# A change to a kernel

A Trainium2 kernel in raw Bass. Each change is traced through the code before it is run; then its result is given, and at the end why.

## The reference

~~~python
import numpy as np
import jax
import jax.numpy as jnp
def _softmax(x, axis=-1):
    return jax.nn.softmax(x, axis=axis)
def _gelu(x):
    return jax.nn.gelu(x, approximate=True)
def _silu(x):
    return jax.nn.silu(x)
def _sigmoid(x):
    return jax.nn.sigmoid(x)
def _layernorm(x, axis=-1, eps=1e-05):
    m = jnp.mean(x, axis=axis, keepdims=True)
    v = jnp.var(x, axis=axis, keepdims=True)
    return (x - m) / jnp.sqrt(v + eps)
def _scatter_add(tgt, idx, src, axis=0):
    return tgt.at[idx].add(src)
def _segment_sum(src, seg, n):
    return jax.ops.segment_sum(src, seg, n)
kernel_name = 'mk_cond_resid_d1_seqx_r2_4806c4'
def setup_inputs(seed: int=0):
    np.random.seed(seed)
    _w = jnp.asarray
    def _rec_inputs():
        import jax
        import jax.numpy as jnp
        _rk = jax.random.key(seed)
        x = 0.000341 + 1 * jax.random.normal(jax.random.fold_in(_rk, 1), (4, 1024, 512), jnp.float32)
        _lenS = 1024 - jax.random.randint(jax.random.fold_in(_rk, 7), (4,), 0, max(1, 1024 // 4) + 1, jnp.int32)
        _lenS2 = 1024 - jax.random.randint(jax.random.fold_in(_rk, 8), (4,), 0, max(1, 1024 // 4) + 1, jnp.int32)
        cond_512 = -0.003599 + 1.01223 * jax.random.normal(jax.random.fold_in(_rk, 11), (4, 256), jnp.float32)
        return (x, cond_512)
    x, cond_512 = _rec_inputs()
    def _L0_cond_setup():
        import jax, jax.numpy as jnp
        import numpy as np
        B, L, D = (8, 1024, 512)
        key = jax.random.key(seed)
        k0, k1, k2, k3 = jax.random.split(key, 4)
        hidden0 = jax.random.normal(k0, (B, D // 2), dtype=jnp.float32)
        hidden1 = jax.random.normal(k1, (B, D // 2), dtype=jnp.float32)
        x = jax.random.normal(k2, (B, L, D), dtype=jnp.float32)
        W = jax.random.normal(k3, (3 * D, D), dtype=jnp.float32) * (1.0 / np.sqrt(3 * D))
        b = jnp.zeros((D,), dtype=jnp.float32)
        return {'hidden0': hidden0, 'hidden1': hidden1, 'x': x, 'W': W, 'b': b}
    _L0_cond_all = _L0_cond_setup()
    _L0_cond_in = {k: v for k, v in _L0_cond_all.items() if k in ('W', 'b')}
    del _L0_cond_all
    return {'x': x, 'cond_512': cond_512, 'L0_cond_W': _L0_cond_in['W'], 'L0_cond_b': _L0_cond_in['b']}
def reference(x, cond_512, L0_cond_W, L0_cond_b):
    import jax
    import jax.numpy as jnp
    def _L0_cond_ref(hidden0, hidden1, x, W, b):
        import jax, jax.numpy as jnp
        import numpy as np
        B, L, D = (8, 1024, 512)
        hidden = jnp.concatenate([hidden0, hidden1], axis=-1)
        x_mean = jnp.mean(x, axis=1, keepdims=True)
        ones_L = jnp.ones((1, L, 1), dtype=x.dtype)
        fused = jnp.concatenate([x, x_mean * ones_L, hidden[:, None, :] * ones_L], axis=-1)
        relation = jax.nn.relu(jnp.einsum('bld,do->blo', fused, W) + b)
        return relation
    x = x + _L0_cond_ref(cond_512, cond_512, x, L0_cond_W, L0_cond_b)
    return x
_drawn_inputs = setup_inputs
def setup_inputs(seed=0):
    import zlib
    import numpy as np
    out = dict(_drawn_inputs(seed))
    spreads = {'L0_cond_b': (0.0, 0.1)}
    factors = {}
    for name, (base, spread) in spreads.items():
        noise = np.random.default_rng([zlib.crc32(name.encode()), seed]).standard_normal(out[name].shape)
        drawn = base * np.exp(spread * noise) if base else spread * noise
        out[name] = jnp.asarray(drawn.astype(out[name].dtype))
    for name, factor in factors.items():
        out[name] = (out[name] * factor).astype(out[name].dtype)
    return out
~~~

## The kernel

This version passes the check below. Lines that stand in the diff are not repeated here, as marked.

~~~python
from contextlib import ExitStack
import concourse.bass as bass
from concourse import mybir
F32 = mybir.dt.float32
F32R = mybir.dt.float32r
BF16 = mybir.dt.bfloat16
ALU = mybir.AluOpType
ACT = mybir.ActivationFunctionType
P = 128
Q = 32
NQ = P // Q
ORDER = (0, 2, 1, 3)
LOW, HIGH = (0, 1), (2, 3)
NL = 512
HL = NL // 2
LB = NL // Q
XT_BANKS = 2
Y_BANKS = 4
# ... lines 19 to 25 stand in the diff
    NK = D // P
    H = L // NL
    G = B * H
    CK = C // P
# ... lines 30 to 44 stand in the diff
    x_rows = x.rearrange("b (h r p) o -> (b h) p r o", h=H, p=P)
    out_rows = out.rearrange("b (h r p) o -> (b h) p r o", h=H, p=P)
# ... lines 47 to 52 stand in the diff
    def as_tiles(rows):
        return rows.rearrange("p t (j m) -> p t j m", j=NQ)
    with ExitStack() as ctx:
        def sb(name, shape, dt=F32):
            return ctx.enter_context(nc.sbuf_tensor(name, shape, dt))
        def psum(name, shape):
# ... lines 59 to 65 stand in the diff
        w2x = sb("w2x", [P, D])
        ones = sb("ones", [P, Q])
        w1h = sb("w1h", [P, NK, NK, P], F32R)
        w1l = sb("w1l", [P, NK, NK, P], F32R)
        xh = sb("xh", [P, SLOTS, NK, NL], F32R)
        xl = sb("xl", [P, SLOTS, NK, NL], F32R)
        relu_t = sb("relu_t", [P, RELU_RING, NL])
        back = sb("back", [P, BACK_RING, LB, Q])
# ... lines 74 to 87 stand in the diff
        ps_xt = psum("ps_xt", [P, XT_BANKS, NL])
# ... lines 89 to 102 stand in the diff
        mean_done, bias_summed, bias_ready = sem("mean_done"), sem("bias_summed"), sem("bias_ready")
        xt_ready, xh_ready, xl_ready = sem("xt_ready"), sem("xh_ready"), sem("xl_ready")
        y_ready, y_saved, relu_done = sem("y_ready"), sem("y_saved"), sem("relu_done")
        turned_back, added, late_added = sem("turned_back"), sem("added"), sem("late_added")
        last_x_landed = sem("last_x_landed")
        bias_stored, last_bias_landed = sem("bias_stored"), sem("last_bias_landed")
# ... lines 109 to 122 stand in the diff
        def load_w2(eng, quadrants):
# ... lines 124 to 140 stand in the diff
            load_x(sp, 1, ORDER)
            load_x(sp, 2, ORDER)
            load_w2(sp, ORDER)
# ... lines 144 to 149 stand in the diff
                load_x(sp, g, ORDER)
# ... lines 151 to 258 stand in the diff
            nc.scalar.activation(two_rows_r[:], two_rows[:], ACT.Copy).then_inc(rows_ready, 1)
            act.wait_ge(last_bias_landed, 16)
            nc.scalar.activation(last_hl[:], last_bias[:, D // 2:D], ACT.Copy).then_inc(last_hi_ready, 1)
# ... lines 262 to 283 stand in the diff
                    dve.wait_ge(added, n + 1 - BACK_RING)
                nc.vector.transpose(back[:, n % BACK_RING], relu_t[:, n % RELU_RING].rearrange("p (lb om) -> p lb om", om=Q)
# ... lines 286 to 292 stand in the diff
                    dve.wait_ge(mean_done, b)
                    dve.wait_ge(w2x_step, NK * b)
                nc.vector.tensor_tensor(bsum[:], xsum[:, H * b + 1], xsum[:, H * b + 2], ALU.add).then_inc(bsum_ready, 1)
                dve.wait_ge(bsum_ready, b + 1)
                nc.vector.tensor_scalar(w2x[:], w2[:, 0], bsum[:, 0:1], None, ALU.mult).then_inc(w2x_step, 1)
                for k in range(1, NK):
                    dve.wait_ge(w2x_step, NK * b + k)
                    nc.vector.scalar_tensor_tensor(out=w2x[:], in0=w2[:, k], scalar=bsum[:, k:k + 1], in1=w2x[:],
                                                   op0=ALU.mult, op1=ALU.add).then_inc(w2x_step, 1)
            def last_rows(step, r, y, cols):
                biased = relu_t[:, NK + r, cols]
                dve.wait_ge(y_ready, NK * LAST + step)
                nc.vector.tensor_tensor(biased, y, last_bias[:, cols], ALU.add).then_inc(last_biased, 1)
                dve.wait_ge(last_biased, step)
                nc.vector.scalar_tensor_tensor(out=last_x[:, r, cols], in0=biased, scalar=0.0, in1=last_x[:, r, cols],
# ... lines 308 to 320 stand in the diff
                    if n + 1 < end and not early:
                        turn_x(n + 1)
            nc.vector.memset(warm[:], 0.0).then_inc(warm_zeroed, 1)
            nc.vector.memset(ones[:], 1.0).then_inc(ones_set, 1)
            nc.vector.memset(two_rows[:], 0.0).then_inc(rows_zeroed, 1)
# ... lines 326 to 333 stand in the diff
            turn_and_split(pieces_to(1), pieces_to(H))
            turn_x(pieces_to(H))
            turn_and_split(pieces_to(H), pieces_to(H + 1))
            mean_terms(0)
            n_x = pieces_to(H + 1)
            turn_x(n_x)
            turn_and_split(n_x, n_x + NK)
            dve.wait_ge(const_summed, 1)
            dve.wait_ge(b_landed, 16 * NQ)
            nc.vector.tensor_tensor(const_row[:], ps_const[:, 0:P], b_row[:], ALU.add).then_inc(const_ready, 1)
            dve.wait_ge(const_ready, 1)
# ... lines 345 to 372 stand in the diff
                if r == NR - 2:
                    low = slice(P // 2, P)
                    dve.wait_ge(last_hi_ready, 1)
                    nc.vector.tensor_tensor(last_hl[low], last_bias[low, D // 2:D], last_hl[low], ALU.subtract).then_inc(last_hl_ready, 1)
                last_rows(r + 1, r, ps_y[:, r].rearrange("p (t j m) -> p j t m", t=NK, j=NQ), slice(0, D))
            last_rows(NR, NR - 1, ps_y[:, NR - 1, 0:D // 2], slice(0, D // 2))
            dve.wait_ge(y_ready, NK * LAST + NR + 1)
            rest = last_x[:, NR - 1, D // 2:D]
            nc.vector.scalar_tensor_tensor(out=rest, in0=ps_y[:, 0, 0:D // 2], scalar=0.0, in1=rest,
                                           op0=ALU.max, op1=ALU.add).then_inc(last_added, 1)
        @block.tensor
        def _(pe):
# ... lines 385 to 396 stand in the diff
                        pe.wait_ge(xl_ready, pieces_to(g) + k + 1)
                    last = product(slot, k, t)
                last.then_inc(y_ready, 1)
            def mean_bias(b):
                pe.wait_ge(w2x_step, NK * b + NK)
# ... lines 402 to 437 stand in the diff
            def const_product():
                pe.wait_ge(cond_spread, 1)
                pe.wait_ge(w3_landed, 16 * 2)
                for r in range(2):
                    for k in range(CK):
                        for j in range(NQ):
                            last = nc.tensor.matmul(ps_const[Q * j:Q * j + Q, 0:P], cond_t[:, k], w3[:, r, k, P * j:P * j + P],
# ... lines 445 to 451 stand in the diff
                    elif t == 1 and k == NK // 2:
                        const_product()
                        mean_bias(0)
                    last = product(H % SLOTS, k, t)
                last.then_inc(y_ready, 1)
# ... lines 457 to 472 stand in the diff
                nc.tensor.matmul(y, xh[:, slot, k, rows], cols_h, start=start, stop=False, skip_group_check=True)
# ... lines 474 to 480 stand in the diff
                    last = last_product(ps_y[:, r], k, r, w1h[:, k], w1l[:, k], k == 0, k == NK - 1)
# ... lines 482 to 488 stand in the diff
                if half == 1:
                    pe.wait_ge(rows_ready, 1)
                    pe.wait_ge(last_hl_ready, 1)
                    nc.tensor.matmul(y, two_rows_r[:], last_hl[:], start=True, stop=False, skip_group_check=True)
                for k in range(NK):
                    js = slice(half * NQ // 2, (half + 1) * NQ // 2)
                    cols_h = w1h[:, k].rearrange("p t (j m) -> p j t m", j=NQ)[:, js]
                    cols_l = w1l[:, k].rearrange("p t (j m) -> p j t m", j=NQ)[:, js]
                    last = last_product(y, k, NR - 1, cols_h, cols_l, k == 0 and half == 0, k == NK - 1)
                last.then_inc(y_ready, 1)
_INS = ['x', 'cond_512', 'L0_cond_W', 'L0_cond_b']
_OUTS = [((4, 1024, 512), 'float32')]
def kernel(**inputs):
    import numpy as _np
    import concourse.bacc as _bacc
    from concourse import mybir as _mybir
    from concourse.bass_utils import run_bass_kernel_spmd as _run
    nc = _bacc.Bacc("TRN2", target_bir_lowering=False, num_devices=1)
    arrays, args = {}, []
    for name in _INS:
        a = _np.ascontiguousarray(inputs[name])
        arrays[f"in_{name}_dram"] = a
        args.append(nc.dram_tensor(f"in_{name}_dram", a.shape, _mybir.dt.from_np(a.dtype), kind="ExternalInput").ap())
    for i, (shape, dtype) in enumerate(_OUTS):
        dt = _mybir.dt.from_np(_np.dtype(dtype))
        args.append(nc.dram_tensor(f"out_{i}_dram", shape, dt, kind="ExternalOutput").ap())
    build(nc, *args)
    r = _run(nc, [arrays], core_ids=[0])
    return r.results[0]["out_0_dram"]
~~~

## The check

Each version is built for the chip and then run in the instruction-level simulator with its race detector on. The run must end, and the outputs must be finite and agree with the reference within bounds. A version can fail by a data race, a semaphore race, a deadlock, NaN or inf, wrong values, a read of memory that it has not written, or a refusal by the build. The simulator fills memory that was never written with NaN and refuses most reads of bytes that still belong to an earlier tile.

## Change 1, to the kernel above

~~~diff
--- before.py
+++ after.py
@@ -19,7 +19,8 @@
 SLOTS = 4
 RELU_RING = 8
 BACK_RING = 4
-WARM = 14
+WARM = 5
+WARM_2 = 3
 def build(nc, x, cond, w, bvec, out):
     B, L, D = x.shape
     C = cond.shape[1]
@@ -30,15 +31,15 @@
     LAST = G - 1
     assert D == NK * P and D == NQ * NK * Q and H == 2 and w.shape == (3 * D, D) and 2 * C == D
     assert B == 4 and NK % XT_BANKS == 0 and NK == Y_BANKS == BACK_RING and RELU_RING == H * NK
-    pieces = [(0, l, HL, k) for l in (0, HL) for k in range(NK)]
-    pieces += [(g, 0, NL, k) for g in range(1, G) for k in range(NK)]
+    pieces = [(g, k) for g in range(1, G) for k in range(NK)]
     def pieces_to(g):
-        return NK * g + NK * (g > 0 if isinstance(g, int) else 1)
-    tiles = [(g, t) for g in range(LAST) for t in range(NK)]
+        return NK * (g - 1)
+    tiles = [(g, t) for g in range(1, LAST) for t in range(NK)]
     DVE_ADDS = 2
-    SAVED = H * NK
-    def steps_of_x(n, ahead):
-        return 1 if SLOTS <= n // NK + ahead < G else 0
+    SAVED = NK
+    def steps_of_x(g, ahead):
+        return 1 if SLOTS <= g + ahead < G else 0
+    DVE_T = NK // 2
     xv = x.rearrange("b (h lb lm) (j e) -> (b h) j lm lb e", h=H, lm=Q, j=NQ)
     ov = out.rearrange("b (h lb lm) (j e) -> (b h) j lm lb e", h=H, lm=Q, j=NQ)
     NR = NL // P
@@ -47,6 +48,7 @@
     wv = w[0:2 * D, :].rearrange("(s j k m) o -> s j m k o", s=2, j=NQ, m=Q)
     w3v = w[2 * D:3 * D, :].rearrange("(r p k) o -> r p k o", r=2, k=CK)
     cv = cond.rearrange("b (j e) -> j b e", j=NQ)
+    first_line = nc.dram_tensor("first_line", [D], F32).ap()
     bias_line = nc.dram_tensor("bias_line", [D], F32).ap()
     def by_tile(rows):
         return rows.rearrange("p (j t m) -> p t j m", j=NQ, t=NK)
@@ -59,7 +61,9 @@
             return ctx.enter_context(nc.psum_tensor(name, shape, F32))
         def sem(name):
             return ctx.enter_context(nc.semaphore(name))
-        xa = sb("xa", [P, G, LB, P])
+        xa = sb("xa", [P, G - 1, LB, P])
+        x0 = sb("x0", [P, NR, D])
+        unit = sb("unit", [P, P])
         w1 = sb("w1", [P, NK, D])
         w2 = sb("w2", [P, NK, D])
         w3 = sb("w3", [P, 2, CK, D])
@@ -74,14 +78,16 @@
         cond_c = sb("cond_c", [P, Q, CK])
         cond_t = sb("cond_t", [P, CK, Q])
         b_row = sb("b_row", [P, P])
+        x0sum = sb("x0sum", [P, NR, NK])
         xsum = sb("xsum", [P, G + 1, NK])
         bsum = sb("bsum", [P, NK])
+        first_bias = sb("first_bias", [P, D])
         last_bias = sb("last_bias", [P, D])
         two_rows = sb("two_rows", [P, P])
         two_rows_r = sb("two_rows_r", [P, P], F32R)
         last_hl = sb("last_hl", [P, D // 2], F32R)
         const_row = sb("const_row", [P, P])
-        bias_row = sb("bias_row", [P, P])
+        bias_row = sb("bias_row", [P, B, P])
         bias = sb("bias", [P, B, NK, Q])
         warm = sb("warm", [P, NL], BF16)
         act_warm = sb("act_warm", [P, 1])
@@ -89,14 +95,19 @@
         ps_y = psum("ps_y", [P, Y_BANKS, NL])
         ps_const = psum("ps_const", [P, NL])
         ps_mean = psum("ps_mean", [P, NL])
-        x0_landed = [sem(f"x0_landed{h}") for h in range(2)]
+        x0_landed = [sem(f"x0_landed{r}") for r in range(NR)]
         x_landed = [sem(f"x_landed{g}") for g in range(G)]
         w1_landed = [sem(f"w1_landed{k}") for k in range(NK - 1)]
         w2_landed, w3_landed = sem("w2_landed"), sem("w3_landed")
         cond_landed, b_landed = sem("cond_landed"), sem("b_landed")
         stored = sem("stored")
         warm_zeroed, cond_zeroed, ones_set = sem("warm_zeroed"), sem("cond_zeroed"), sem("ones_set")
-        w1h_ready, w1l_ready = sem("w1h_ready"), sem("w1l_ready")
+        w1h_ready, w1h_rest_ready, w1l_ready = sem("w1h_ready"), sem("w1h_rest_ready"), sem("w1l_ready")
+        unit_filled, unit_ready = sem("unit_filled"), sem("unit_ready")
+        x0_ordered = sem("x0_ordered")
+        x0t_ready, x0h_ready, x0l_ready, x0_summed = sem("x0t_ready"), sem("x0h_ready"), sem("x0l_ready"), sem("x0_summed")
+        first_stored, first_bias_landed = sem("first_stored"), sem("first_bias_landed")
+        first_biased, first_added = sem("first_biased"), sem("first_added")
         cond_spread, const_summed, const_ready = sem("cond_spread"), sem("const_summed"), sem("const_ready")
         halves_summed, bsum_ready = sem("halves_summed"), sem("bsum_ready")
         w2x_step = sem("w2x_step")
@@ -109,14 +120,12 @@
         last_biased, last_added = sem("last_biased"), sem("last_added")
         rows_zeroed, rows_set, rows_ready = sem("rows_zeroed"), sem("rows_set"), sem("rows_ready")
         last_hi_ready, last_hl_ready = sem("last_hi_ready"), sem("last_hl_ready")
-        def load_x0(eng, half, quadrants):
-            lbs = slice(half * LB // 2, (half + 1) * LB // 2)
-            for j in quadrants:
-                eng.dma_start(xa[Q * j:Q * j + Q, 0, lbs], xv[0, j, :, lbs]).then_inc(x0_landed[half], 16)
+        def load_x0(eng, r, first=0, end=P):
+            eng.dma_start(x0[first:end, r], x_rows[0, first:end, r]).then_inc(x0_landed[r], 16)
         def load_x(eng, g, quadrants):
             for l in range(0, LB, LB // H):
                 for j in quadrants:
-                    eng.dma_start(xa[Q * j:Q * j + Q, g, l:l + LB // H], xv[g, j, :, l:l + LB // H]).then_inc(x_landed[g], 16)
+                    eng.dma_start(xa[Q * j:Q * j + Q, g - 1, l:l + LB // H], xv[g, j, :, l:l + LB // H]).then_inc(x_landed[g], 16)
         def load_w1(eng, first, end, quadrants):
             for j in quadrants:
                 eng.dma_start(w1[Q * j:Q * j + Q, first:end], wv[0, j, :, first:end]).then_inc(w1_landed[first], 16)
@@ -124,17 +133,27 @@
             for j in quadrants:
                 eng.dma_start(w2[Q * j:Q * j + Q], wv[1, j]).then_inc(w2_landed, 16)
         last_x = w3[:].rearrange("p r k o -> p (r k) o")
+        y0 = w1
+        def x0_part(r, all_k=False):
+            return 1 if r == 0 and not all_k else r + 2
+        def turned_x0(r):
+            return ps_xt[:, r % XT_BANKS].rearrange("p (k l) -> p k l", k=NK)
+        x0_blocks = w3[:].rearrange("p r k o -> p (r k) o")
+        def by_block(rows):
+            return rows.rearrange("p (j k m) -> p k j m", j=NQ, k=NK)
         def store_last(eng, r, cols, added_steps):
             eng.wait_ge(last_added, added_steps)
             eng.dma_start(out_rows[LAST, :, r, cols], last_x[:, r, cols]).then_inc(stored, 16)
         block = ctx.enter_context(nc.Block())
         @block.sync
         def _(sp):
-            load_x0(sp, 0, LOW)
+            load_x0(sp, 0, 0, P // 2)
             load_w1(sp, 0, 1, LOW)
+            load_x0(sp, 1, 0, P // 2)
             load_w1(sp, 1, 2, LOW)
-            load_w1(sp, 2, NK, LOW)
-            load_x0(sp, 1, LOW)
+            load_x0(sp, 2)
+            load_w1(sp, 2, NK, ORDER)
+            load_x0(sp, 3)
             sp.wait_ge(cond_zeroed, 1)
             for j in range(NQ):
                 sp.dma_start(cond_c[Q * j:Q * j + B], cv[j].rearrange("b (m k) -> b m k", k=CK)).then_inc(cond_landed, 16)
@@ -144,6 +163,7 @@
             for j in range(NQ):
                 sp.dma_start(b_row[Q * j:Q * j + Q], bvec[P * j:P * j + P].partition_broadcast(Q)).then_inc(b_landed, 16)
             load_x(sp, 3, ORDER)
+            sp.wait_ge(x0t_ready, NR + 1)
             for r in range(2):
                 sp.dma_start(w3[:, r], w3v[r]).then_inc(w3_landed, 16)
             for g in range(SLOTS, G):
@@ -151,108 +171,139 @@
             sp.wait_ge(const_summed, 1)
             for r in range(NR):
                 sp.dma_start(last_x[:, r], x_rows[LAST, :, r]).then_inc(last_x_landed, 16)
-            for g in range(LAST):
+            for g in range(1, LAST):
                 if g == LAST - 2:
                     sp.wait_ge(bias_summed, B)
                     for j in range(NQ):
-                        sp.dma_start(bias_line[P * j:P * j + P], bias_row[Q * j + B - 1]).then_inc(bias_stored, 16)
+                        sp.dma_start(bias_line[P * j:P * j + P], bias_row[Q * j + B - 1, B - 1]).then_inc(bias_stored, 16)
                     sp.wait_ge(bias_stored, 16 * NQ)
                     sp.dma_start(last_bias[:], bias_line.partition_broadcast(P)).then_inc(last_bias_landed, 16)
                 if g < LAST - 1:
-                    sp.wait_ge(added, NK * (g + 1))
+                    sp.wait_ge(added, NK * g)
                 else:
-                    sp.wait_ge(added, NK * LAST - DVE_ADDS)
+                    sp.wait_ge(added, NK * (LAST - 1) - DVE_ADDS)
                     sp.wait_ge(late_added, DVE_ADDS)
                 for j in ORDER:
-                    sp.dma_start(ov[g, j], xa[Q * j:Q * j + Q, g]).then_inc(stored, 16)
+                    sp.dma_start(ov[g, j], xa[Q * j:Q * j + Q, g - 1]).then_inc(stored, 16)
+                if g == SLOTS:
+                    for r in range(NR):
+                        sp.wait_ge(first_added, r + 1)
+                        sp.dma_start(out_rows[0, :, r], x0[:, r]).then_inc(stored, 16)
             for r in range(NR - 1):
                 store_last(sp, r, slice(0, D), r + 1)
             store_last(sp, NR - 1, slice(D // 2, D), NR + 1)
-            sp.wait_ge(stored, 16 * (NQ * LAST + NR + 1))
+            sp.wait_ge(stored, 16 * (NQ * (LAST - 1) + NR + NR + 1))
         @block.gpsimd
         def _(pool):
+            nc.gpsimd.memset(unit[:], 1.0).then_inc(unit_filled, 1)
+            pool.wait_ge(unit_filled, 1)
+            nc.gpsimd.affine_select(out=unit[:], in_=unit[:], pattern=[[-1, P]], compare_op=ALU.is_equal, fill=0.0,
+                                    base=0, channel_multiplier=1).then_inc(unit_ready, 1)
             nc.gpsimd.memset(cond_c[:], 0.0).then_inc(cond_zeroed, 1)
             for k in range(NK):
                 pool.wait_ge(w1_landed[min(k, NK - 2)], 16 * NQ)
                 pool.wait_ge(w1h_ready, k + 1)
+                if k == 0:
+                    pool.wait_ge(w1h_rest_ready, 1)
                 nc.gpsimd.tensor_tensor(as_tiles(w1l[:, k]), by_tile(w1[:, k]), as_tiles(w1h[:, k]),
                                         ALU.subtract).then_inc(w1l_ready, 1)
             def residual(g, t, n):
                 pool.wait_ge(turned_back, n)
                 rows = xa[:, g, :, Q * t:Q * t + Q]
                 nc.gpsimd.tensor_tensor(rows, rows, back[:, t], ALU.add).then_inc(added, 1)
-            with pool.Fori(0, LAST - 1) as g:
+            for t in range(NK):
+                residual(0, t, t + 1)
+            pool.wait_ge(first_bias_landed, 16)
+            for r in range(NR):
+                pool.wait_ge(y_saved, r + 1)
+                nc.gpsimd.tensor_tensor(y0[:, r], y0[:, r], first_bias[:], ALU.add).then_inc(first_biased, 1)
+            with pool.Fori(1, LAST - 2) as g:
                 for t in range(NK):
                     residual(g, t, NK * g + t + 1)
             for t in range(NK - DVE_ADDS):
-                residual(LAST - 1, t, NK * (LAST - 1) + t + 1)
+                residual(LAST - 2, t, NK * (LAST - 2) + t + 1)
         @block.scalar
         def _(act):
-            load_x0(act, 0, HIGH)
+            load_x0(act, 0, P // 2, P)
             act.wait_ge(ones_set, 1)
             nc.scalar.activation(act_warm[:], ones[:, 0:1], ACT.Relu)
             load_w1(act, 0, 1, HIGH)
+            load_x0(act, 1, P // 2, P)
             load_w1(act, 1, 2, HIGH)
-            load_w1(act, 2, NK, HIGH)
-            load_x0(act, 1, HIGH)
             def w1_high(k):
                 act.wait_ge(w1_landed[min(k, NK - 2)], 16 * NQ)
-                nc.scalar.activation(as_tiles(w1h[:, k]), by_tile(w1[:, k]), ACT.Copy).then_inc(w1h_ready, 1)
+                ts = slice(0, NK if k else DVE_T)
+                nc.scalar.activation(as_tiles(w1h[:, k])[:, ts], by_tile(w1[:, k])[:, ts], ACT.Copy).then_inc(w1h_ready, 1)
+            def x0_high(r, ks=slice(0, NK)):
+                act.wait_ge(x0t_ready, x0_part(r, ks.stop == NK))
+                nc.scalar.activation(xh[:, 0, ks, P * r:P * r + P], turned_x0(r)[:, ks], ACT.Copy).then_inc(x0h_ready, 1)
             def x_high(n):
-                g, l, nl, k = pieces[n]
-                part = g + 1 if g else l // HL
+                g, k = pieces[n]
                 act.wait_ge(xt_ready, n + 1)
-                nc.scalar.activation(xh[:, g % SLOTS, k, l:l + nl], ps_xt[:, n % XT_BANKS, 0:nl], ACT.Copy,
-                                     accum_out=xsum[:, part, k:k + 1]).then_inc(xh_ready, 1)
+                nc.scalar.activation(xh[:, g % SLOTS, k], ps_xt[:, n % XT_BANKS], ACT.Copy,
+                                     accum_out=xsum[:, g + 1, k:k + 1]).then_inc(xh_ready, 1)
+            def save_rows(r):
+                act.wait_ge(y_ready, r + 1)
+                act.wait_ge(w1l_ready, NK)
+                nc.scalar.activation(by_tile(y0[:, r]), ps_y[:, r].rearrange("p (t j m) -> p t j m", t=NK, j=NQ), ACT.Copy).then_inc(y_saved, 1)
             def save(n):
-                act.wait_ge(y_ready, n + 1)
-                nc.scalar.activation(relu_t[:, n % RELU_RING], ps_y[:, n % Y_BANKS], ACT.Copy).then_inc(y_saved, 1)
+                act.wait_ge(y_ready, NR + n + 1)
+                nc.scalar.activation(relu_t[:, n], ps_y[:, n], ACT.Copy).then_inc(y_saved, 1)
             def relu(n):
                 g, t = tiles[n]
                 products, slot = ps_y[:, t], n % RELU_RING
                 if n < SAVED:
-                    act.wait_ge(y_saved, n + 1)
+                    act.wait_ge(y_saved, NR + n + 1)
                     products = relu_t[:, slot]
                 else:
-                    act.wait_ge(y_ready, n + 1)
-                    act.wait_ge(turned_back, n + 1 - RELU_RING)
-                if n % (H * NK) == 0:
+                    act.wait_ge(y_ready, NR + n + 1)
+                    if n >= RELU_RING:
+                        act.wait_ge(turned_back, n + 1 - RELU_RING)
+                if t == 0 and (g == 1 or g % H == 0):
                     act.wait_ge(bias_ready, g // H + 1)
                 nc.scalar.activation(relu_t[:, slot], products, ACT.Relu,
                                      bias=bias[:, g // H, t, g // H:g // H + 1]).then_inc(relu_done, 1)
-            x_high(0)
-            x_high(1)
+            x0_high(0, slice(0, 1))
             w1_high(0)
+            x0_high(0, slice(1, NK))
+            x0_high(1)
             w1_high(1)
-            for k in range(2, NK):
-                x_high(k)
-                w1_high(k)
-            for n in range(NK, pieces_to(H) - 2):
-                x_high(n)
-            save(0)
-            x_high(pieces_to(H) - 2)
-            x_high(pieces_to(H) - 1)
-            for n in range(1, NK):
-                save(n)
+            x0_high(2)
+            w1_high(2)
+            w1_high(3)
+            x0_high(3)
+            n_x = pieces_to(1)
+            x_high(n_x)
+            x_high(n_x + 1)
+            save_rows(0)
+            x_high(n_x + 2)
+            save_rows(1)
+            x_high(n_x + 3)
+            save_rows(2)
+            save_rows(3)
             n_x = pieces_to(H)
             x_high(n_x)
             x_high(n_x + 1)
-            save(NK)
+            save(0)
             x_high(n_x + 2)
             x_high(n_x + 3)
-            save(NK + 1)
-            save(NK + 2)
+            save(1)
+            save(2)
             n_x += NK
             x_high(n_x)
             x_high(n_x + 1)
-            save(NK + 3)
+            save(3)
             x_high(n_x + 2)
             x_high(n_x + 3)
             n_x += NK
-            assert n_x == pieces_to(SLOTS) and SAVED == 2 * NK
+            act.wait_ge(bias_summed, 1)
+            act.dma_start(first_line.rearrange("(j e) -> j e", j=NQ), bias_row[0:P:Q, 0]).then_inc(first_stored, 16)
             for n in range(len(tiles)):
                 relu(n)
-                for _n in range(steps_of_x(n, 2)):
+                if n == SAVED - 1:
+                    act.wait_ge(first_stored, 16)
+                    act.dma_start(first_bias[:], first_line.partition_broadcast(P)).then_inc(first_bias_landed, 16)
+                for _n in range(steps_of_x(tiles[n][0], 2)):
                     x_high(n_x)
                     n_x += 1
             act.wait_ge(rows_set, 2)
@@ -262,22 +313,32 @@
             store_last(act, NR - 1, slice(0, D // 2), NR)
         @block.vector
         def _(dve):
+            def x0_low(r, ks=slice(0, NK)):
+                dve.wait_ge(x0h_ready, x0_part(r, ks.stop == NK))
+                nc.vector.tensor_tensor(xl[:, 0, ks, P * r:P * r + P], turned_x0(r)[:, ks], xh[:, 0, ks, P * r:P * r + P],
+                                        ALU.subtract).then_inc(x0l_ready, 1)
+            def order_x0(r, ks=slice(0, NK)):
+                if ks.start == 0:
+                    dve.wait_ge(x0_landed[r], 16 * 2 if r < 2 else 16)
+                nc.vector.tensor_copy(x0_blocks[:, r].rearrange("p (k j m) -> p k j m", k=NK, j=NQ)[:, ks],
+                                      by_block(x0[:, r])[:, ks]).then_inc(x0_ordered, 1)
+            def x0_sum(r):
+                nc.vector.tensor_reduce(out=x0sum[:, r], in_=turned_x0(r), op=ALU.add, axis=mybir.AxisListType.X).then_inc(x0_summed, 1)
             def turn_x(n):
-                g, l, nl, k = pieces[n]
+                g, k = pieces[n]
                 if k == 0:
-                    if g == 0:
-                        dve.wait_ge(x0_landed[l // HL], 16 * NQ)
-                    else:
-                        dve.wait_ge(x_landed[g], 16 * NQ * H)
+                    dve.wait_ge(x_landed[g], 16 * NQ * H)
                 if n >= XT_BANKS:
                     dve.wait_ge(xl_ready, n + 1 - XT_BANKS)
-                nc.vector.transpose(ps_xt[:, n % XT_BANKS, 0:nl],
-                                    xa[:, g, l // Q:(l + nl) // Q, Q * k:Q * k + Q]).then_inc(xt_ready, 1)
+                else:
+                    dve.wait_ge(x0l_ready, x0_part(NR - XT_BANKS + n))
+                    dve.wait_ge(x0_summed, NR - XT_BANKS + n + 1)
+                nc.vector.transpose(ps_xt[:, n % XT_BANKS], xa[:, g - 1, :, Q * k:Q * k + Q]).then_inc(xt_ready, 1)
             def x_low(n):
-                g, l, nl, k = pieces[n]
+                g, k = pieces[n]
                 dve.wait_ge(xh_ready, n + 1)
-                nc.vector.tensor_tensor(xl[:, g % SLOTS, k, l:l + nl], ps_xt[:, n % XT_BANKS, 0:nl],
-                                        xh[:, g % SLOTS, k, l:l + nl], ALU.subtract).then_inc(xl_ready, 1)
+                nc.vector.tensor_tensor(xl[:, g % SLOTS, k], ps_xt[:, n % XT_BANKS], xh[:, g % SLOTS, k],
+                                        ALU.subtract).then_inc(xl_ready, 1)
             def turn_back(n):
                 dve.wait_ge(relu_done, n + 1)
                 if n >= BACK_RING:
@@ -286,7 +347,9 @@
                                     ).then_inc(turned_back, 1)
             def mean_terms(b):
                 if b == 0:
-                    nc.vector.tensor_tensor(xsum[:, 1], xsum[:, 0], xsum[:, 1], ALU.add).then_inc(halves_summed, 1)
+                    dve.wait_ge(x0_summed, NR)
+                    nc.vector.tensor_reduce(out=xsum[:, 1], in_=x0sum[:].rearrange("p r k -> p k r"), op=ALU.add,
+                                            axis=mybir.AxisListType.X).then_inc(halves_summed, 1)
                     dve.wait_ge(w2_landed, 16 * NQ)
                     dve.wait_ge(halves_summed, 1)
                 else:
@@ -308,13 +371,13 @@
                                                op0=ALU.max, op1=ALU.add).then_inc(last_added, 1)
             def sum_bias(b):
                 dve.wait_ge(mean_done, b + 1)
-                nc.vector.scalar_tensor_tensor(out=bias_row[:], in0=ps_mean[:, 0:P], scalar=1.0 / L, in1=const_row[:],
+                nc.vector.scalar_tensor_tensor(out=bias_row[:, b], in0=ps_mean[:, 0:P], scalar=1.0 / L, in1=const_row[:],
                                                op0=ALU.mult, op1=ALU.add).then_inc(bias_summed, 1)
                 dve.wait_ge(bias_summed, b + 1)
-                nc.vector.transpose(bias[:, b], bias_row[:].rearrange("p (t b) -> p t b", b=Q)).then_inc(bias_ready, 1)
+                nc.vector.transpose(bias[:, b], bias_row[:, b].rearrange("p (t b) -> p t b", b=Q)).then_inc(bias_ready, 1)
             def turn_and_split(first, end):
                 for n in range(first, end):
-                    early = n + 1 < end and pieces[n + 1][3] > 0
+                    early = n + 1 < end and pieces[n + 1][1] > 0
                     if early:
                         turn_x(n + 1)
                     x_low(n)
@@ -326,8 +389,22 @@
             dve.wait_ge(rows_zeroed, 1)
             for p in (0, P // 2):
                 nc.vector.memset(two_rows[p:p + 1], 1.0).then_inc(rows_set, 1)
-            turn_x(0)
-            turn_and_split(0, pieces_to(1))
+            order_x0(0, slice(0, 1))
+            order_x0(0, slice(1, NK))
+            x0_low(0, slice(0, 1))
+            dve.wait_ge(w1_landed[0], 16 * NQ)
+            nc.vector.tensor_copy(as_tiles(w1h[:, 0])[:, DVE_T:NK], by_tile(w1[:, 0])[:, DVE_T:NK]).then_inc(w1h_rest_ready, 1)
+            order_x0(1)
+            x0_low(0, slice(1, NK))
+            x0_low(1)
+            x0_sum(0)
+            order_x0(2)
+            x0_sum(1)
+            x0_low(2)
+            order_x0(3)
+            x0_sum(2)
+            x0_low(3)
+            x0_sum(3)
             dve.wait_ge(cond_landed, 16 * NQ)
             nc.vector.transpose(cond_t[:], cond_c[:].rearrange("p m k -> p k m")).then_inc(cond_spread, 1)
             turn_x(pieces_to(1))
@@ -345,28 +422,37 @@
             sum_bias(0)
             mean_terms(1)
             n_x = pieces_to(SLOTS)
+            def add_first(r):
+                dve.wait_ge(first_biased, r + 1)
+                nc.vector.scalar_tensor_tensor(out=x0[:, r], in0=y0[:, r], scalar=0.0, in1=x0[:, r],
+                                               op0=ALU.max, op1=ALU.add).then_inc(first_added, 1)
             for n in range(len(tiles)):
-                if n == 2:
-                    sum_bias(1)
-                elif n == NK * (H + 1):
+                g, t = tiles[n]
+                if t == 0 and g == H + 1:
+                    add_first(0)
+                    add_first(1)
                     sum_bias(2)
-                elif n == NK * H * (B - 1):
+                elif t == 0 and g == H + 3:
+                    add_first(2)
+                    add_first(3)
+                elif t == 0 and g == LAST - 1:
                     sum_bias(B - 1)
                 turn_back(n)
+                if n == 0:
+                    sum_bias(1)
                 if n >= len(tiles) - DVE_ADDS:
-                    g, t = tiles[n]
-                    rows = xa[:, g, :, Q * t:Q * t + Q]
+                    rows = xa[:, g - 1, :, Q * t:Q * t + Q]
                     dve.wait_ge(turned_back, n + 1)
                     nc.vector.tensor_tensor(rows, rows, back[:, t], ALU.add).then_inc(late_added, 1)
-                for _n in range(steps_of_x(n, 3)):
-                    if n % NK == 0:
+                for _n in range(steps_of_x(g, 3)):
+                    if t == 0:
                         turn_x(n_x)
-                    if n % NK < NK - 1:
+                    if t < NK - 1:
                         turn_x(n_x + 1)
                     x_low(n_x)
                     n_x += 1
-                if n // NK + SLOTS - 1 < G and n // NK > 0 and n // NK % H == 0 and n % NK == NK - 1:
-                    mean_terms(n // NK // H + 1)
+                if g in (H, 2 * H) and t == NK - 1:
+                    mean_terms(g // H + 1)
             dve.wait_ge(last_bias_landed, 16)
             dve.wait_ge(last_x_landed, 16 * NR)
             for r in range(NR - 1):
@@ -385,12 +471,10 @@
             pe.wait_ge(warm_zeroed, 1)
             for _n in range(WARM):
                 nc.tensor.matmul(ps_mean[:], warm[:, 0:P], warm[:], start=True, stop=True)
-            def mm(t, ls, lhs, rhs, start=False, stop=False):
-                return nc.tensor.matmul(ps_y[:, t, ls], lhs, rhs, start=start, stop=stop, skip_group_check=True)
-            def product(slot, k, t, ls=slice(0, NL)):
-                mm(t, ls, w1h[:, k, t], xh[:, slot, k, ls], start=(k == 0))
-                mm(t, ls, w1h[:, k, t], xl[:, slot, k, ls])
-                return mm(t, ls, w1l[:, k, t], xh[:, slot, k, ls], stop=(k == NK - 1))
+            def product(slot, k, t):
+                nc.tensor.matmul(ps_y[:, t], w1h[:, k, t], xh[:, slot, k], start=(k == 0), stop=False, skip_group_check=True)
+                nc.tensor.matmul(ps_y[:, t], w1h[:, k, t], xl[:, slot, k], start=False, stop=False, skip_group_check=True)
+                return nc.tensor.matmul(ps_y[:, t], w1l[:, k, t], xh[:, slot, k], start=False, stop=(k == NK - 1), skip_group_check=True)
             def tile(g, slot, t):
                 for k in range(NK):
                     if t == 0:
@@ -402,36 +486,70 @@
                 for j in range(NQ):
                     last = nc.tensor.matmul(ps_mean[Q * j:Q * j + Q, 0:P], ones[:, 0:Q], w2x[:, P * j:P * j + P], start=True, stop=True)
                 last.then_inc(mean_done, 1)
-            def group0_low(half, k):
-                ls = slice(half * HL, (half + 1) * HL)
-                if half == 0:
+            def turn_x0(r):
+                if r == 0:
+                    pe.wait_ge(unit_ready, 1)
+                if r >= XT_BANKS:
+                    pe.wait_ge(x0l_ready, x0_part(r - XT_BANKS, True))
+                    pe.wait_ge(x0_summed, r - XT_BANKS + 1)
+                for k in range(NK):
+                    if k < 2:
+                        pe.wait_ge(x0_ordered, x0_part(r, k > 0))
+                    last = nc.tensor.transpose(turned_x0(r)[:, k], x0_blocks[:, r, P * k:P * k + P], unit[:])
+                    if k == NK - 1 or r + k == 0:
+                        last.then_inc(x0t_ready, 1)
+            def rows_high(r, k):
+                pe.wait_ge(x0h_ready, x0_part(r, k > 0))
+                if r == 0:
+                    pe.wait_ge(w1h_ready, k + 1)
+                    if k == 0:
+                        pe.wait_ge(w1h_rest_ready, 1)
+                rows = slice(P * r, P * r + P)
+                nc.tensor.matmul(ps_y[:, r], xh[:, 0, k, rows], w1h[:, k], start=(k == 0), stop=False, skip_group_check=True)
+            def rows_low_x(r, k):
+                pe.wait_ge(x0l_ready, x0_part(r, k > 0))
+                rows = slice(P * r, P * r + P)
+                nc.tensor.matmul(ps_y[:, r], xl[:, 0, k, rows], w1h[:, k], start=False, stop=False, skip_group_check=True)
+            def rows_low_w(r, k):
+                if r == 0:
                     pe.wait_ge(w1l_ready, k + 1)
-                for t in range(NK):
-                    mm(t, ls, w1l[:, k, t], xh[:, 0, k, ls])
-            for half in range(2):
-                ls = slice(half * HL, (half + 1) * HL)
-                for k in range(NK):
-                    pe.wait_ge(xh_ready, NK * half + k + 1)
-                    if half == 0:
-                        pe.wait_ge(w1h_ready, k + 1)
-                    if half == 1 and k == NK - 1:
-                        pe.wait_ge(xl_ready, NK * H)
-                        for t in range(NK):
-                            mm(t, ls, w1h[:, k, t], xh[:, 0, k, ls])
-                            mm(t, ls, w1h[:, k, t], xl[:, 0, k, ls])
-                            mm(t, ls, w1l[:, k, t], xh[:, 0, k, ls], stop=True).then_inc(y_ready, 1)
-                        break
-                    for t in range(NK):
-                        mm(t, ls, w1h[:, k, t], xh[:, 0, k, ls], start=(half == 0 and k == 0))
-                    pe.wait_ge(xl_ready, NK * half + k + 1)
-                    for t in range(NK):
-                        mm(t, ls, w1h[:, k, t], xl[:, 0, k, ls])
-                    if half == 0 and k > 0:
-                        group0_low(half, k - 1)
-                    elif half == 1:
-                        group0_low(half, k)
-                if half == 0:
-                    group0_low(half, NK - 1)
+                rows = slice(P * r, P * r + P)
+                last = nc.tensor.matmul(ps_y[:, r], xh[:, 0, k, rows], w1l[:, k], start=False, stop=(k == NK - 1), skip_group_check=True)
+                if k == NK - 1:
+                    last.then_inc(y_ready, 1)
+            turn_x0(0)
+            for _n in range(WARM_2):
+                nc.tensor.matmul(ps_mean[:, 0:HL], warm[:, 0:P], warm[:, 0:HL], start=True, stop=True)
+            rows_high(0, 0)
+            rows_low_x(0, 0)
+            turn_x0(1)
+            rows_low_w(0, 0)
+            rows_high(1, 0)
+            rows_low_w(1, 0)
+            rows_low_x(1, 0)
+            rows_high(0, 1)
+            rows_low_x(0, 1)
+            rows_high(1, 1)
+            rows_low_x(1, 1)
+            turn_x0(2)
+            rows_low_w(0, 1)
+            rows_low_w(1, 1)
+            for k in (0, 1):
+                rows_high(2, k)
+                rows_low_x(2, k)
+                rows_low_w(2, k)
+            for k in (2, 3):
+                for r in range(3):
+                    rows_high(r, k)
+                    rows_low_x(r, k)
+                if k == 2:
+                    turn_x0(3)
+                for r in range(3):
+                    rows_low_w(r, k)
+            for k in range(NK):
+                rows_high(3, k)
+                rows_low_x(3, k)
+                rows_low_w(3, k)
             for t in range(NK):
                 pe.wait_ge(y_saved, t + 1)
                 tile(1, 1, t)
@@ -445,7 +563,7 @@
                                                     start=(r == 0 and k == 0), stop=(r == 1 and k == CK - 1))
                 last.then_inc(const_summed, 1)
             for t in range(NK):
-                pe.wait_ge(y_saved, NK + t + 1)
+                pe.wait_ge(y_saved, NR + t + 1)
                 for k in range(NK):
                     if t == 0:
                         pe.wait_ge(xl_ready, pieces_to(H) + k + 1)
@@ -457,16 +575,13 @@
                 if t == 2:
                     pe.wait_ge(bias_ready, 1)
                     mean_bias(1)
-            with pe.Fori(1, B - 1) as b:
+            for g in range(H + 1, LAST):
                 for t in range(NK):
-                    pe.wait_ge(relu_done, NK * H * b + t + 1)
-                    tile(H * b + 1, (H * b + 1) % SLOTS, t)
-                for t in range(NK):
-                    pe.wait_ge(relu_done, NK * (H * b + 1) + t + 1)
-                    tile(H * b + H, (H * b + H) % SLOTS, t)
-                    if t == 2:
-                        pe.wait_ge(bias_ready, b + 1)
-                        mean_bias(b + 1)
+                    pe.wait_ge(relu_done, NK * (g - 2) + t + 1)
+                    tile(g, g % SLOTS, t)
+                    if g % H == 0 and t == 2:
+                        pe.wait_ge(bias_ready, g // H)
+                        mean_bias(g // H)
             def last_product(y, k, r, cols_h, cols_l, start, stop):
                 rows = slice(P * r, P * r + P)
                 slot = LAST % SLOTS
@@ -474,7 +589,7 @@
                 nc.tensor.matmul(y, xh[:, slot, k, rows], cols_l, start=False, stop=False, skip_group_check=True)
                 return nc.tensor.matmul(y, xl[:, slot, k, rows], cols_h, start=False, stop=stop, skip_group_check=True)
             for r in range(NR - 1):
-                pe.wait_ge(relu_done, NK * (LAST - 1) + r + 1)
+                pe.wait_ge(relu_done, NK * (LAST - 2) + r + 1)
                 for k in range(NK):
                     if r == 0:
                         pe.wait_ge(xl_ready, pieces_to(LAST) + k + 1)
@@ -482,7 +597,7 @@
                 last.then_inc(y_ready, 1)
             for half in range(2):
                 if half == 0:
-                    pe.wait_ge(relu_done, NK * LAST)
+                    pe.wait_ge(relu_done, NK * (LAST - 1))
                 else:
                     pe.wait_ge(last_biased, 1)
                 y = ps_y[:, (NR - 1) * (1 - half), 0:D // 2]
~~~

### Trace

1. Hunks in diff order.
- Constants: `WARM` 14 to 5, new `WARM_2`. `pieces` and `tiles` drop group 0, `pieces_to(g)=4(g-1)`, `SAVED=4`.
- Storage: new DRAM `first_line`. `xa` has 7 groups. New `x0`, `unit`, `x0sum`, `first_bias`; `bias_row` gains a batch index. New semaphores.
- Loads: `x0` by rows, two DMAs for r=0,1 and one for r=2,3. `y0` aliases `w1`; `x0_blocks` aliases `w3`.
- Sync: w3 is loaded after `x0t_ready` 5. Outputs run over g=1..6, plus four `x0` rows.
- GpSimd: identity, w1l, residuals shifted by one, `first_biased`.
- ScalarE: `x0_high`, split `w1_high(0)`, `save_rows`, first-bias DMAs.
- VectorE: `order_x0`, `x0_low`, `x0_sum`, `add_first`, shifted loop.
- TensorE: `turn_x0` into `ps_xt`, row products into `ps_y`, unrolled loop over g.

2. Does SBUF still fit? G=8, CK=2. Bytes per partition:
- xa 57344, x0 8192, unit 512: 66048.
- w1, w2, w3 24576; w2x 2048; ones 128: 92800.
- w1h, w1l 16384; xh, xl 65536: 174720.
- relu_t 16384, back 8192: 199296.
- cond_c, cond_t, b_row 1024; x0sum 64; xsum 144; bsum 16: 200544.
- first_bias, last_bias 4096; two_rows pair 1024; last_hl 1024; const_row 512: 207200.
- bias_row, bias 4096; warm 1024; act_warm 4: 212324.

The Trainium skill's SBUF page gives 224 minus 16 KiB, which is 212992. The slack is a few hundred bytes, so the printed tensors fit, narrowly. PSUM is 2+4+1+1 = 8 banks.

3. Is the group 0 layout right? `by_block` sends column j*128+k*32+m to block k, position j*32+m. The transpose puts it on partition j*32+m, which is what the blockwise transpose of `xa` gives. Row r*128+p lands at xh position P*r+p. The identity comes from `affine_select` on p-i equal to 0. Its in-place read waits `unit_filled`, and `turn_x0(0)` waits `unit_ready`. Transpose output, input and `unit` are all fp32. The layout is right.

4. Do the x0 counts agree? `x0_part` gives 1 then 2 for r=0, and 3, 4, 5 for r=1..3. `x0_ordered`, `x0h_ready` and `x0l_ready` each get five increments in that order. `x0t_ready` gets one after r=0,k=0 and one at each k=3, also five. `turn_x0(2)` waits `x0l_ready` 2 and `x0_summed` 1; `turn_x0(3)` waits 3 and 2. The first `turn_x(0)` waits 4 and 3, and `turn_x(1)` waits 5 and 4. Bank reuse between different r is therefore covered. `x0_landed` totals 32, 32, 16, 16, as waited.

5. What happens inside r=0, where one bank is handed over in parts? TensorE runs:
`last = nc.tensor.transpose(turned_x0(r)[:, k], ...)` with `if k == NK - 1 or r + k == 0: last.then_inc(x0t_ready, 1)`.
After k=0 the count is 1. ScalarE's `x0_high(0, slice(0, 1))` waits `x0_part(0, False)` = 1 and reads columns 0..127 of `ps_xt` bank 0. TensorE goes on to k=1, whose only wait is `x0_ordered` 2. That comes from `order_x0(0, slice(1, NK))`, which VectorE issues directly after the first copy with no wait on ScalarE. So k=1..3 write columns 128..511 of the same 2 KiB bank, on all partitions, while ScalarE may be reading it. Does any line order them? `x0h_ready` is not waited on by TensorE until `rows_high(0, 0)`, after all four transposes. None does.

6. Do disjoint columns excuse it? The Trainium skill's PSUM page says that a TensorE write and a ScalarE or VectorE access to one bank and quadrant collide even at different addresses, and that software must guard by bank and quadrant. The bytes are disjoint, but the bank is not. `x0_low(0, slice(0, 1))` waits only `x0h_ready` 1, so VectorE may also read bank 0 beside the remaining transposes, and beside ScalarE's `x0_high(0, slice(1, NK))`. That page counts read against read too. For r≥1 there is a single hand-over at k=3, and this fault does not recur.

7. Are the reused buffers safe? `save_rows` writes `y0`=w1 after `w1l_ready` 4. GpSimd reached that after `w1h_ready` and `w1h_rest_ready`, so every reader of w1 is finished. w3 is reloaded after `x0t_ready` 5, so the last transpose has read `x0_blocks`. `last_x` waits `const_summed`. All closed.

8. Group 0's products: `w1h[:, k]` as moving operand gives columns (t j m), and `by_tile(y0[:, r])` restores natural order. `y_ready` rises for r=0,1,2 and then 3. Later tiles use NR+n+1, and after group 6 it is 4+24=28, matching `NK * LAST + step`. `tile(1,1,t)` waits `y_saved` t+1, and group 2 waits 4+t+1. Closed.

9. Bias and mean: xsum[1] is the sum of `x0sum` after `x0_summed` 4, and xsum[2] comes from group 1. b=2 uses slots 5 and 6 at the end of g=2, when group 5 has been split. `bias_row[0:P:Q, 0]` steps partitions in dim 0 of a DMA and carries batch 0's row from each quadrant. `first_stored` 16 precedes the read of `first_line`. Closed.

10. Can the main loop deadlock? At n=0 VectorE runs `turn_back(0)`, then `sum_bias(1)`, which needs group 2's t=2. That needs `y_saved` 7, given by `save(2)` before ScalarE's loop. `x_low(12)` needs `x_high(12)` after `relu(4)`, whose `bias_ready` 2 is already given. At n=8 `sum_bias(2)` needs `relu_done` 11; `relu(10)` needs `turned_back` 3. At n=20 `sum_bias(3)` needs `relu_done` 19; `relu(18)` needs `turned_back` 11. No cycle.

11. Last trips: GpSimd adds 4+16+2=22, and sync waits 24-2. `stored` gets 24+4+5=33 DMAs, as waited. Group 6 now fills relu_t slots 4..7, which `last_rows` overwrites. VectorE's `turned_back` 24 wait at n=23 comes first. Closed.

12. Weighing: data flow, counts and aliases close. The narrow space total fits. What remains is step 5: unordered accesses to `ps_xt` bank 0 by TensorE and ScalarE, met at the start of the run. TensorE's k=1 can start as soon as k=0 ends, since its copy was queued earlier, so overlap is likely. The forecast is a PSUM bank conflict. The doubt is whether the check counts by bank or by byte; by byte the version would pass.

Verdict before the run: it fails with a data race (chance of passing: 42 in 100).

### Result

The version failed with a data race.

~~~text
PsumBankConflict: PSUM bank conflict (core 0): Activation READ(ps_xt) and the earlier PE WRITE(ps_xt) both use PSUM bank 0, partitions 0-31, and nothing orders them: the earlier instruction is PE instruction #9 and engine Activation is only synchronized with PE instructions through #6.
Prior Instruction I-805 :  PE Matmult out=[dt.float32@ps_xt_set+384:[[1024, 128], [1, 128]]] in=[dt.float32@unit_set:[[128, 128], [1, 128]], dt.float32@w3_set+384:[[2048, 128], [1, 128]]] start_tensor_calc=True stop_tensor_calc=True is_transpose=True tile_size=(128, 128) tile_position=(0, 0)  update:S[x0t_ready]++1
Current Instruction I-296 : ACT Activation wait:S[x0t_ready]>=1 out=[dt.float32r@xh_set:[[8192, 128], [1, 128]]] in=[dt.float32@ps_xt_set:[[1024, 128], [1, 128]], 0, 1, 0] func=ActivationFunctionType.Copy  update:S[x0h_ready]++1
~~~

## Trying a fix

Steps 5 and 6 found this: PE #9, I-805, is the k=3 transpose (five warm matmuls plus four), while I-296 waited `x0t_ready` 1, which covers only #6, k=0. Both the ScalarE wait and the VectorE `x0h_ready` wait for r=0 must count 2, closing the read pair too.

~~~diff
--- before.py
+++ after.py
@@ -236,5 +236,5 @@
                 nc.scalar.activation(as_tiles(w1h[:, k])[:, ts], by_tile(w1[:, k])[:, ts], ACT.Copy).then_inc(w1h_ready, 1)
             def x0_high(r, ks=slice(0, NK)):
-                act.wait_ge(x0t_ready, x0_part(r, ks.stop == NK))
+                act.wait_ge(x0t_ready, x0_part(r, True))
                 nc.scalar.activation(xh[:, 0, ks, P * r:P * r + P], turned_x0(r)[:, ks], ACT.Copy).then_inc(x0h_ready, 1)
             def x_high(n):
@@ -315,5 +315,5 @@
         def _(dve):
             def x0_low(r, ks=slice(0, NK)):
-                dve.wait_ge(x0h_ready, x0_part(r, ks.stop == NK))
+                dve.wait_ge(x0h_ready, x0_part(r, True))
                 nc.vector.tensor_tensor(xl[:, 0, ks, P * r:P * r + P], turned_x0(r)[:, ks], xh[:, 0, ks, P * r:P * r + P],
                                         ALU.subtract).then_inc(x0l_ready, 1)
~~~

`x0t_ready` 2 follows all four transposes of r=0, and `x0h_ready` 2 follows both ScalarE reads, so bank 0 passes whole from engine to engine. Increments and other counts stay. The new risk is a cycle: `x0_low(0, slice(0, 1))` now needs `w1_high(0)` done, but that needs only `w1_landed[0]`, and `x0t_ready` 2 needs only the first two VectorE copies. No space is added; a second hidden fault is the main doubt. Chance of passing: 80 in 100.

The patched version passed the check.

The run confirms that bank 0's hand-over of r=0 is now ordered; the patched version was not run on a chip. It cures the fault. No run tested the VectorE hunk alone; its need rests on the rule in step 6 that reads of one bank and quadrant by two engines also collide, since with a wait for 1 nothing orders `x0_low(0, slice(0, 1))` against `x0_high(0, slice(1, NK))`. It gives up the early k=0 reads, with `x0_low(0, slice(0, 1))` now behind `w1_high(0)`. A `pe.wait_ge(x0l_ready, 1)` before k=1 is another place, untested. The forecast's "needs only the first two VectorE copies" is false: `turn_x0(0)` also waits for `unit_ready`.

## Why change 1 failed

The deciding rule is the Trainium skill's PSUM page: two engines must be ordered per bank and 32-partition quadrant, not per address. Before the change, one VectorE transpose filled each piece in `ps_xt`, ScalarE read it after `xt_ready`, and the next write of that bank waited for `xl_ready`. By that page an overlap on a chip raises `PSUM_COLLISION` and can return wrong data; no chip was run.

The trace in hindsight. The forecast before the first run was right. Steps 5 and 6 decided it and hold: step 5 names the early increment, the missing wait and the exact ScalarE read, and step 6 supplies the bank rule. Recounted and confirmed: 212324 bytes against about 208 KiB, 8 banks, five increments each of `x0_ordered`, `x0t_ready`, `x0h_ready` and `x0l_ready`, four of `x0_summed`, 22 GpSimd adds, 33 stores. The first result settles step 12's doubt about counting "by bank or by byte": by bank. Step 12's "overlap is likely" is a guess about timing, which no run shows. Step 6's further pairs, `x0_low(0, slice(0, 1))` beside the transposes and beside `x0_high(0, slice(1, NK))`, are not in the message. The patched version orders both, since that VectorE read now waits for `x0h_ready` 2.

To carry over. When a change hands over part of a PSUM bank early to another engine, check whether the producer still writes, or a third engine reads or writes, elsewhere in that bank and quadrant with nothing to order the two accesses; disjoint columns do not separate them, and two reads by different engines count too.
